# A change to a kernel

A Trainium2 kernel in Tile for eight cores. Each change is traced through the code before it is run; then its result is given, and at the end why.

## The inputs

From the reference program:

~~~python
kernel_name = 'mk_prb_d1_jaxref_r8_b42707'
_drawn_inputs = setup_float32
def setup_float32(seed: int=0):
    np.random.seed(seed)
    _w = jnp.asarray
    def _L0_attn_setup():
        import jax, jax.numpy as jnp
        import numpy as np
        B, T, D, R = (4, 256, 128, 32)
        key = jax.random.key(0)
        kx, ku = jax.random.split(key)
        x = jax.random.normal(kx, (B, T, D), dtype=jnp.float32)
        U = jax.random.normal(ku, (D, R), dtype=jnp.float32) * 0.05
        return {'x': x, 'U': U}
    _L0_attn_in = _L0_attn_setup()
    def _L0_ffn_setup():
        import jax, jax.numpy as jnp
        import numpy as np
        B, S, H = (4, 256, 128)
        E, K = (8, 2)
        I_R, I_S = (4 * H, 8 * H)
        CAP_FACTOR = 1.25
        SCALE = 1.0
        key = jax.random.key(0)
        ks = jax.random.split(key, 9)
        std = 0.02
        return {'x': jax.random.normal(ks[0], (B, S, H), jnp.float32), 'router_w': std * jax.random.normal(ks[1], (E, H), jnp.float32), 'rg': std * jax.random.normal(ks[2], (E, H, I_R), jnp.float32), 'ru': std * jax.random.normal(ks[3], (E, H, I_R), jnp.float32), 'rd': std * jax.random.normal(ks[4], (E, I_R, H), jnp.float32), 'sg': std * jax.random.normal(ks[5], (H, I_S), jnp.float32), 'su': std * jax.random.normal(ks[6], (H, I_S), jnp.float32), 'sd': std * jax.random.normal(ks[7], (I_S, H), jnp.float32)}
    _L0_ffn_in = _L0_ffn_setup()
    _d = {'L0_attn_x': _L0_attn_in['x'], 'L0_attn_U': _L0_attn_in['U'], 'L0_ffn_router_w': _L0_ffn_in['router_w'], 'L0_ffn_rg': _L0_ffn_in['rg'], 'L0_ffn_ru': _L0_ffn_in['ru'], 'L0_ffn_rd': _L0_ffn_in['rd'], 'L0_ffn_sg': _L0_ffn_in['sg'], 'L0_ffn_su': _L0_ffn_in['su'], 'L0_ffn_sd': _L0_ffn_in['sd']}
    _x0 = _d['L0_attn_x']
    _d['L0_attn_x'] = jax.random.normal(jax.random.fold_in(jax.random.key(0), 1), (4, 512, 128), dtype=_x0.dtype)
    del _x0
    return _d
def setup_float32(seed=0):
    import zlib
    import numpy as np
    out = dict(_drawn_inputs(seed))
    spreads = {}
    factors = {'L0_attn_U': 8.0,
     'L0_ffn_router_w': 8.0,
     'L0_ffn_rg': 8.0,
     'L0_ffn_ru': 8.0,
     'L0_ffn_rd': 8.0,
     'L0_ffn_sg': 6.802,
     'L0_ffn_su': 6.762,
     'L0_ffn_sd': 6.765}
    for name, (base, spread) in spreads.items():
        noise = np.random.default_rng([zlib.crc32(name.encode()), seed]).standard_normal(out[name].shape)
        drawn = base * np.exp(spread * noise) if base else spread * noise
        out[name] = jnp.asarray(drawn.astype(out[name].dtype))
    for name, factor in factors.items():
        out[name] = (out[name] * factor).astype(out[name].dtype)
    return out
def setup_inputs():
    return {k: jnp.asarray(v).astype(jnp.bfloat16) for k, v in setup_float32(0).items()}
~~~

## The kernel

This version passes the check below.

~~~python
import concourse.bass as bass
from concourse import mybir
A = mybir.AluOpType
F = mybir.ActivationFunctionType
AX = mybir.AxisListType
BF = mybir.dt.bfloat16
FH = mybir.dt.float16
FP = mybir.dt.float32
ENG = mybir.EngineType
CAP = 320
CHUNKS = [(0, 128), (128, 128), (256, 64)]
BIG = 512.0
OFFMAX = 400.0
LN_EPS = 1e-5
RMS_EPS = 1.1920928955078125e-07
NR = 130
def input_shard_spec():
    return {
        "L0_attn_x": (("core_a", "core_b"), "hbm", None),
        "L0_ffn_rg": (("core_a", "core_b", "hbm"), None, None),
        "L0_ffn_ru": (("core_a", "core_b", "hbm"), None, None),
        "L0_ffn_rd": (("core_a", "core_b", "hbm"), None, None),
    }
def kernel(tc, ins, outs):
    nc = tc.nc
    with (
        tc.sbuf_pool(name="sb", bufs=1) as sb,
        tc.psum_pool(name="ps", bufs=1) as ps,
        tc.manual_schedule(engines={ENG.PE, ENG.Activation, ENG.DVE, ENG.Pool, ENG.SP}),
    ):
        body(tc, nc, sb, ps, ins, outs)
def body(tc, nc, sb, ps, ins, outs):
    V, G, T, SC = nc.vector, nc.gpsimd, nc.tensor, nc.scalar
    x_d = ins["L0_attn_x"][:, :, :].rearrange("a t h -> (a t) h")
    out_d = outs[0][:, :, :].flatten_outer_dims().rearrange("(r p i) h -> p r (i h)", r=8, i=2)
    def S(shape, dtype, name):
        return sb.tile(shape, dtype, name=name)
    def P(shape, dtype, name, tag, bufs):
        return ps.tile(shape, dtype, name=name, tag=tag, bufs=bufs)
    x = S([128, 2, 128], BF, "x")
    nc.sync.dma_start(out=x[:], in_=x_d.rearrange("(i p) h -> p i h", i=2))
    SC.preload_act_table(F.Silu)
    rw = S([8, 128], BF, "rw")
    SC.dma_start(out=rw[:], in_=ins["L0_ffn_router_w"][:, :])
    sg = S([128, 1024], BF, "sg")
    nc.sync.dma_start(out=sg[:], in_=ins["L0_ffn_sg"][:, :])
    su = S([128, 1024], BF, "su")
    nc.sync.dma_start(out=su[:], in_=ins["L0_ffn_su"][:, :])
    u = S([128, 128], BF, "u")
    nc.sync.dma_start(out=u[:, 0:32], in_=ins["L0_attn_U"][:, :])
    rga = S([128, 512], BF, "rga")
    rgb = S([128, 512], BF, "rgb")
    rua = S([128, 512], BF, "rua")
    rub = S([128, 512], BF, "rub")
    for ta, tb, name in ((rga, rgb, "L0_ffn_rg"), (rua, rub, "L0_ffn_ru")):
        src = ins[name][:, :, :].rearrange("e h i -> h (e i)")
        nc.sync.dma_start(out=ta[1:128, :], in_=src[0:127, :])
        nc.sync.dma_start(out=ta[0:1, :], in_=src[127:128, :])
        nc.sync.dma_start(out=tb[:], in_=src[127:128, :].to_broadcast([128, 512]))
    rd = S([128, 4, 128], BF, "rd")
    sd = S([128, 8, 128], BF, "sd")
    xr = S([128, 2, 128], BF, "xr")
    ones_b = S([128, 128], BF, "ones_b")
    V.memset(ones_b[:], 1.0)
    wz = S([128, 512], BF, "wz")
    V.memset(wz[:], 0.0)
    pid_v = V.partition_id()
    ident = S([128, 128], BF, "ident")
    G.affine_select(out=ident[:], in_=ones_b[:], pattern=[[-1, 128]], compare_op=A.is_equal,
                    fill=0.0, base=0, channel_multiplier=1)
    tri_i = S([128, 128], BF, "tri_i")
    G.affine_select(out=tri_i[:], in_=ones_b[:], pattern=[[1, 128]], compare_op=A.is_ge,
                    fill=0.0, base=0, channel_multiplier=-1)
    nhalf = S([128, 4], FP, "nhalf")
    G.memset(nhalf[:], -0.5)
    iota_c = S([128, 128, 8], BF, "iota_c")
    G.iota(iota_c[:], [[1, 128], [0, 8]], base=1, channel_multiplier=0,
           allow_small_or_imprecise_dtypes=True)
    cidx = S([128, 3], FP, "cidx")
    G.iota(cidx[:], [[128, 3]], base=int(BIG) + 1, channel_multiplier=1,
           allow_small_or_imprecise_dtypes=True)
    identh = S([128, 128], FH, "identh")
    G.tensor_copy(identh[:], ident[:])
    rmask = S([128, 32], FP, "rmask")
    V.memset(rmask[:, 0:16], 1.0)
    V.memset(rmask[:, 16:32], 0.0)
    zero16 = S([128, 16], FP, "zero16")
    V.memset(zero16[:], 0.0)
    offs = S([128, 17], FP, "offs")
    V.memset(offs[:, 0:1], 0.0)
    nones = S([32, 128], FP, "nones")
    V.memset(nones[:], 0.0)
    for c in (32, 64, 96):
        V.memset(nones[:, c:c + 1], -0.5)
    kq = S([128, 256], BF, "kq")
    qt = S([97, 256], BF, "qt")
    pwarm = P([128, 512], FP, "pwarm", "b", 1)
    def warm(n, cols=128):
        for _ in range(n):
            T.matmul(pwarm[:, 0:cols], lhsT=ones_b[:], rhs=wz[:, 0:cols], start=True, stop=True)
    msg = S([128, 32], BF, "msg")
    msg_all = S([128, 8, 32], BF, "msg_all")
    xw = S([128, 2 * NR + 16], BF, "xw")
    xw_all = S([128, 8, 2 * NR + 16], BF, "xw_all")
    xn = xw[:, 0:2 * NR].rearrange("p (i f) -> p i f", i=2)
    xn_all = xw_all[:, :, 0:2 * NR].rearrange("p r (i f) -> p r i f", i=2)
    kq_all = S([128, 8, 256], BF, "kq_all")
    eo = [S([n, 128], BF, f"eo{k}") for k, (_, n) in enumerate(CHUNKS)]
    eo_all = [S([n, 8, 128], BF, f"eo_all{k}") for k, (_, n) in enumerate(CHUNKS)]
    fin = S([128, 256], BF, "fin")
    fin_all = S([128, 8, 256], BF, "fin_all")
    V.memset(xn[:, :, 0:1], 0.0)
    V.memset(xn[:, :, 129:130], 1.0)
    V.memset(u[:, 32:128], 0.0)
    V.memset(qt[0:64, :], 0.0)
    V.memset(qt[64:97, :], 1.0)
    pid_t = T.partition_id()
    warm(2, 384)
    warm(1, 256)
    shared = [msg_all[:], xw_all[:], kq_all[:]] + [t[:] for t in eo_all] + [fin_all[:]]
    with tc.collective(replica_groups=[list(range(8))], shared_outs=shared, sems=8) as cc:
        s_msg, s_xa, s_xb, s_kq, s_e0, s_e1, s_e2, s_fin = cc.sems
        s_e = [s_e0, s_e1, s_e2]
        pid_g = G.partition_id()
        def bcast(dst, src, sem):
            n = cc.remote_dma_broadcast_einops(dst, src, remote_sem=sem, repeat="R p f -> S p R f")
            cc.wait_inc(sem, n, acquire=[dst])
        pxt = P([128, 2, 128], BF, "pxt", "sm", 2)
        for i in range(2):
            T.transpose(pxt[:, i], x[:, i], ident[:])
        prw = P([128, 8], BF, "prw", "sm", 2)
        T.transpose(prw[:], rw[:], ident[0:8, 0:8])
        xt = S([128, 2, 128], BF, "xt")
        rwt = S([128, 8], BF, "rwt")
        SC.copy(xt[:], pxt[:])
        SC.copy(rwt[:], prw[:])
        warm(5)
        st = S([128, 2, 6], FP, "st")
        mv = S([128, 2, 2], FP, "mv")
        for i in range(2):
            V.bn_stats(st[:, i], x[:, i])
        for i in range(2):
            V.bn_aggr(mv[:, i], st[:, i])
        pv = S([128, 4], FP, "pv")
        V.tensor_scalar(pv[:, 0:2], mv[:, :, 1], LN_EPS, None, A.add)
        V.tensor_scalar(pv[:, 2:4], mv[:, :, 1], 1.0 + RMS_EPS, RMS_EPS * LN_EPS, A.mult, A.add)
        rs = S([128, 4], FP, "rs")
        G.tensor_tensor(rs[:], pv[:], nhalf[:], A.pow)
        pws = P([128, 8], FP, "pws", "sm", 2)
        T.matmul(pws[:], lhsT=ones_b[:], rhs=rwt[:], start=True, stop=True)
        pl = P([128, 2, 8], FP, "pl", "a", 1)
        for i in range(2):
            T.matmul(pl[:, i], lhsT=xt[:, i], rhs=rwt[:], start=True, stop=True)
        warm(9)
        corr = S([128, 2, 8], FP, "corr")
        V.tensor_tensor(corr[:], pws[:].unsqueeze(1).to_broadcast([128, 2, 8]),
                        mv[:, :, 0:1].to_broadcast([128, 2, 8]), A.mult)
        lg = S([128, 2, 8], FP, "lg")
        m8 = S([128, 2, 8], FP, "m8")
        V.tensor_tensor(lg[:], pl[:], corr[:], A.subtract)
        for i in range(2):
            V.max(m8[:, i], lg[:, i])
        sel = S([128, 2, 8], BF, "sel")
        V.tensor_tensor(sel[:], lg[:], m8[:, :, 1:2].to_broadcast([128, 2, 8]), A.is_ge)
        pp = P([128, 2, 8], FP, "pp", "sm", 2)
        T.matmul(pp[:], lhsT=tri_i[:], rhs=sel[:], start=True, stop=True)
        pc = P([128, 16], FP, "pc", "a", 1)
        T.matmul(pc[:], lhsT=ones_b[:], rhs=sel[:].rearrange("p i e -> p (i e)"), start=True, stop=True)
        warm(2)
        sm = S([128, 2], FP, "sm")
        zb = S([128, 2], FP, "zb")
        V.tensor_tensor(sm[:], m8[:, :, 0], m8[:, :, 1], A.add)
        V.scalar_tensor_tensor(zb[:], sm[:], -0.5, rs[:, 2:4], A.mult, A.mult)
        th = S([128, 2, 8], FP, "th")
        for i in range(2):
            SC.activation(th[:, i], lg[:, i], F.Tanh, scale=rs[:, 2 + i:3 + i], bias=zb[:, i:i + 1])
        V.tensor_tensor(msg[:, 0:16].rearrange("p (i e) -> p i e", i=2), pp[:], sel[:], A.mult)
        V.tensor_copy(msg[:, 16:32], pc[:])
        bcast(msg_all[:], msg[:], s_msg)
        V.tensor_scalar(xn[:, 0, 1:129], x[:, 0], mv[:, 0, 0:1], rs[:, 0:1], A.subtract, A.mult)
        bcast(xw_all[:, :, 0:NR], xw[:, 0:NR], s_xa)
        V.tensor_scalar(xn[:, 1, 1:129], x[:, 1], mv[:, 1, 0:1], rs[:, 1:2], A.subtract, A.mult)
        V.tensor_scalar(xw[:, 2 * NR:], th[:].rearrange("p i e -> p (i e)"), 0.5, 0.5, A.mult, A.add)
        bcast(xw_all[:, :, NR:], xw[:, NR:], s_xb)
        qbig = S([128, 2, 8], FP, "qbig")
        V.scalar_tensor_tensor(qbig[:], pp[:], BIG, sel[:], A.add, A.mult)
        pxn = P([128, 2, 128], BF, "pxn", "sm", 2)
        for i in range(2):
            T.transpose(pxn[:, i], xn[:, i, 1:129], ident[:])
        warm(2)
        xnt = S([128, 256], BF, "xnt")
        SC.copy(xnt[:], pxn[:].rearrange("p i t -> p (i t)"))
        hs = S([128, 8, 256], BF, "hs")
        sgs = S([128, 8, 256], BF, "sgs")
        pus, pgs = [], []
        def shared_mm(c, tags=(("gu", 4), ("gu", 4))):
            pg = P([128, 2, 256], FP, f"pg{c}", *tags[0])
            pu = P([128, 2, 256], FP, f"pu{c}", *tags[1])
            pgs.append(pg)
            pus.append(pu)
            for j in range(2):
                T.matmul(pg[:, j], lhsT=sg[:, 2 * c + j::8], rhs=xnt[:], start=True, stop=True)
            for j in range(2):
                T.matmul(pu[:, j], lhsT=su[:, 2 * c + j::8], rhs=xnt[:], start=True, stop=True)
        def shared_silu(c):
            SC.activation(sgs[:, 2 * c:2 * c + 2], pgs[c][:], F.Silu)
            if c < 2:
                sus = S([128, 2, 256], BF, f"sus{c}")
                SC.copy(sus[:], pus[c][:])
                pus[c] = sus
        def shared_mult(c, eng):
            eng.tensor_tensor(hs[:, 2 * c:2 * c + 2], sgs[:, 2 * c:2 * c + 2], pus[c][:], A.mult)
        py = P([128, 256], FP, "py", "sm", 2)
        T.matmul(py[:], lhsT=u[:], rhs=xnt[:], start=True, stop=True)
        shared_mm(0)
        SC.copy(kq[0:32], py[0:32])
        shared_silu(0)
        shared_mm(1)
        qc = S([128, 2, 8, 2], BF, "qc")
        for j in (1, 0):
            V.tensor_copy(qc[:, j], msg_all[:].rearrange("p r (k i e) -> p k r i e", k=2, i=2)[:, j, :, :, bass.ds(pid_v, 1)]
                          .rearrange("p r i o -> p r (i o)"))
        V.tensor_tensor_scan(offs[:, 1:17], qc[:, 1].rearrange("p r i -> p (r i)"), zero16[:], 0.0, A.add, A.add)
        offi = S([128, 16], mybir.dt.int32, "offi")
        V.tensor_scalar(offi[:], offs[:, 0:16], float(CAP), None, A.min)
        oh = S([128, 128, 16], BF, "oh")
        for h in range(2):
            V.tensor_tensor(oh[:, :, 8 * h:8 * h + 8], iota_c[:],
                            qc[:, 0, 4 * h:4 * h + 4].rearrange("p r i -> p (r i)").unsqueeze(1).to_broadcast([128, 128, 8]),
                            A.is_equal)
        _, first = nc.values_load_multi_w_load_instructions(
            offi[0:1, :], engines=(ENG.PE,), min_val=0, max_val=CAP,
            skip_runtime_bounds_check_because="sums of counts, capped by the min above")
        own = S([128, 8, 16], FP, "own")
        G.tensor_tensor(own[:].rearrange("p e (r i) -> p e r i", i=2),
                        msg_all[:].rearrange("p r (k i e) -> p k e r i", k=2, i=2)[:, 1],
                        rmask[:, bass.ds(16 - 2 * pid_g, 16)].rearrange("p (r i) -> p r i", i=2)
                        .unsqueeze(1).to_broadcast([128, 8, 8, 2]), A.mult)
        ysq = S([32, 256], FP, "ysq")
        G.tensor_tensor(ysq[:], kq[0:32], kq[0:32], A.mult)
        rgd = S([128, 512], BF, "rgd")
        rud = S([128, 512], BF, "rud")
        G.tensor_tensor(rgd[:], rga[:], rgb[:], A.subtract)
        V.tensor_copy(xn_all[:, :, :, 0], xw_all[:, :, 2 * NR:].rearrange("p r (i e) -> p r i e", i=2)
                      [:, :, :, bass.ds(pid_v, 1)].rearrange("p r i o -> p r (i o)"))
        offo = S([128, 2, 8], FP, "offo")
        V.tensor_reduce(offo[:, 0], own[:], AX.X, A.add)
        V.tensor_tensor(rud[:], rua[:], rub[:], A.subtract)
        V.tensor_tensor(offo[:, 1], offo[:, 0], msg[:, 16:24], A.add)
        gpos = S([128, 2, 8], FH, "gpos")
        pn = P([128, 256], FP, "pn", "sm", 2)
        T.matmul(pn[:], lhsT=u[:], rhs=xnt[:], start=True, stop=False)
        shared_silu(1)
        SC.dma_start(out=rd[:], in_=ins["L0_ffn_rd"][:, :, :].rearrange("e (p k) h -> p (e k) h", k=4))
        SC.dma_start(out=sd[:], in_=ins["L0_ffn_sd"][:, :].rearrange("(p k) h -> p k h", k=8))
        SC.dma_start(out=xr[:], in_=x_d.rearrange("(p i) h -> p i h", i=2))
        pg2 = P([128, 2, 256], FP, "pg2", "gu", 4)
        for j in range(2):
            T.matmul(pg2[:, j], lhsT=sg[:, 4 + j::8], rhs=xnt[:], start=True, stop=True)
        T.matmul(pn[:], lhsT=nones[:], rhs=ysq[:], start=False, stop=True)
        SC.copy(kq[:], pn[:])
        V.tensor_tensor(kq[96:97, :], pn[96:97, :], kq[96:97, :], A.subtract)
        V.scalar_tensor_tensor(gpos[:], offo[:], OFFMAX, qbig[:], A.min, A.add)
        shared_mult(0, G)
        G.tensor_copy(qt[0:33], kq[0:33])
        G.memset(kq[32:33, :], 1.0)
        bcast(kq_all[0:97], kq[0:97], s_kq)
        shared_mult(1, G)
        SC.activation(sgs[:, 4:6], pg2[:], F.Silu)
        pxg = P([128, 512], FP, "pxg", "sm", 2)
        T.matmul(pxg[:], lhsT=ones_b[:], rhs=wz[:], start=True, stop=False)
        posb = S([128, 8, 2, 128], FH, "posb")
        pbs = {}
        def pos_mm(e2, tag):
            pb = P([128, 2, 2, 128], FP, f"pb{e2}", tag, 1)
            pbs[e2] = pb
            for j in range(2):
                for i in range(2):
                    e = e2 * 2 + j
                    T.matmul(pb[:, j, i], lhsT=gpos[:, i, e:e + 1].to_broadcast([128, 128]), rhs=identh[:], start=True, stop=True)
        def pos_copy(e2):
            SC.copy(posb[:, 2 * e2:2 * e2 + 2], pbs[e2][:])
        for t in range(16):
            T.matmul(pxg[:, bass.ds(first[t], 128)], lhsT=xn_all[:, t // 2, t % 2, 0:128], rhs=oh[:, :, t],
                     start=False, stop=(t == 15))
        pu2 = P([128, 2, 256], FP, "pu2", "gu", 4)
        for j in range(2):
            T.matmul(pu2[:, j], lhsT=su[:, 4 + j::8], rhs=xnt[:], start=True, stop=True)
        pgs.append(pg2)
        pus.append(pu2)
        shared_mm(3, (("a", 1), ("b", 1)))
        xgt = S([128, CAP], BF, "xgt")
        SC.copy(xgt[:, 0:128], pxg[:, 0:128])
        V.tensor_copy(xgt[:, 128:320], pxg[:, 128:320])
        shared_mult(2, V)
        shared_silu(3)
        shared_mult(3, V)
        eg = [S([128, 4, n], BF, f"eg{k}") for k, (_, n) in enumerate(CHUNKS)]
        eh = [S([128, 4, n], BF, f"eh{k}") for k, (_, n) in enumerate(CHUNKS)]
        wv = S([128, 3], FP, "wv")
        pe, peg, peu = [None] * 3, [None] * 3, [None] * 3
        def gate_up(k):
            c0, n = CHUNKS[k]
            peg[k] = P([128, 4, n], FP, f"peg{k}", "gu", 4)
            peu[k] = P([128, 4, n], FP, f"peu{k}", "gu", 4)
            for j in range(4):
                T.matmul(peg[k][:, j], lhsT=rgd[:, j::4], rhs=xgt[:, c0:c0 + n], start=True, stop=True)
            for j in range(4):
                T.matmul(peu[k][:, j], lhsT=rud[:, j::4], rhs=xgt[:, c0:c0 + n], start=True, stop=True)
        def silu_mult(k):
            SC.activation(eg[k][:], peg[k][:], F.Silu)
            V.tensor_tensor(eh[k][:], eg[k][:], peu[k][:], A.mult)
        def weights():
            pw = P([128, 3], FP, "pw", "sm", 2)
            for k, (c0, n) in enumerate(CHUNKS):
                T.matmul(pw[0:n, k:k + 1], lhsT=xgt[:, c0:c0 + n], rhs=ident[:, 0:1], start=True, stop=True)
            V.tensor_copy(wv[:, 0:2], pw[:, 0:2])
            V.tensor_copy(wv[0:64, 2:3], pw[0:64, 2:3])
        def down(k):
            n = CHUNKS[k][1]
            pe[k] = P([n, 128], FP, f"pe{k}", "sm", 2)
            for j in range(4):
                T.matmul(pe[k][:], lhsT=eh[k][:, j], rhs=rd[:, j], start=(j == 0), stop=(j == 3))
        def send(k):
            n = CHUNKS[k][1]
            V.tensor_scalar(eo[k][:], pe[k][:], wv[0:n, k:k + 1], None, A.mult)
            bcast(eo_all[k][:], eo[k][:], s_e[k])
        gk = [S([n, 8, 256], BF, f"g{k}") for k, (_, n) in enumerate(CHUNKS)]
        def combine_onehot(k, h):
            n = CHUNKS[k][1]
            a, b = 4 * h, 4 * h + 4
            V.tensor_scalar(gk[k][:, a:b].rearrange("p e t -> p (e t)"), posb[0:n, a:b].rearrange("p e i t -> p (e i t)"),
                            cidx[0:n, k:k + 1], None, A.is_equal)
        gate_up(0)
        weights()
        gate_up(1)
        silu_mult(0)
        pos_mm(0, "a")
        silu_mult(1)
        pos_copy(0)
        down(0)
        send(0)
        pos_mm(1, "b")
        gate_up(2)
        silu_mult(2)
        pos_copy(1)
        pos_mm(2, "a")
        down(1)
        send(1)
        pos_copy(2)
        pos_mm(3, "b")
        down(2)
        send(2)
        pos_copy(3)
        kb = (pid_t // 2) * 2
        pr = S([128, 4, 256], BF, "pr")
        for c in range(2):
            psc = P([128, 2, 256], FP, f"psc{c}", "gu", 4)
            for j in range(2):
                T.matmul(psc[:, j], lhsT=kq_all[0:97, bass.ds(kb + c, 1), j * 128:(j + 1) * 128].rearrange("p r t -> p (r t)"),
                         rhs=qt[:], start=True, stop=True)
            SC.activation(pr[:, 2 * c:2 * c + 2], psc[:], F.Exp, scale=2.0)
        for k, h in ((0, 0), (1, 0), (0, 1), (1, 1), (2, 0), (2, 1)):
            combine_onehot(k, h)
        po = [P([128, 128], FP, "po0", "a", 1), P([128, 128], FP, "po1", "b", 1)]
        for i in range(2):
            for k in range(8):
                T.matmul(po[i][:], lhsT=hs[:, k, i::2], rhs=sd[:, k], start=(k == 0), stop=False)
        def combine(k):
            for i in range(2):
                for e in range(8):
                    T.matmul(po[i][:], lhsT=gk[k][:, e, i::2], rhs=eo_all[k][:, e], start=False, stop=(k == 2 and e == 7))
        combine(0)
        base = S([128, 2, 128], FP, "base")
        rinv = S([128, 2], FP, "rinv")
        for i in range(2):
            pav = P([128, 129], FP, f"pav{i}", "sm", 2)
            for j in range(4):
                T.matmul(pav[:], lhsT=pr[:, j, i::2],
                         rhs=xn_all[:, bass.ds(kb + j // 2, 1), j % 2, 1:130].rearrange("p r h -> p (r h)"),
                         start=(j == 0), stop=(j == 3))
            V.reciprocal(rinv[:, i:i + 1], pav[:, 128:129])
            V.scalar_tensor_tensor(base[:, i], pav[:, 0:128], rinv[:, i:i + 1], xr[:, i], A.mult, A.add)
        combine(1)
        combine(2)
        for i in range(2):
            V.tensor_tensor(fin[:, i * 128:(i + 1) * 128], base[:, i], po[i][:], A.add)
        bcast(fin_all[:], fin[:], s_fin)
    nc.sync.dma_start(out=out_d, in_=fin_all[:])
~~~

## The check

Each version is built for the chip and then run in the instruction-level simulator with its race detector on. The run must end, and the outputs must be finite and agree with the reference within bounds. A version can fail by a data race, a semaphore race, a deadlock, NaN or inf, wrong values, a read of memory that it has not written, or a refusal by the build. The simulator fills memory that was never written with NaN and refuses most reads of bytes that still belong to an earlier tile. Tile gives a tile its slot at its first write; tiles of one tag take their slots in the order in which the code first writes them, while other ready work may be reordered; a deadlock over slots is found when the kernel is built.

## Change 1, to the kernel above

~~~diff
--- before.py
+++ after.py
@@ -204,7 +204,7 @@
                 T.matmul(pu[:, j], lhsT=su[:, 2 * c + j::8], rhs=xnt[:], start=True, stop=True)
         def shared_silu(c):
             SC.activation(sgs[:, 2 * c:2 * c + 2], pgs[c][:], F.Silu)
-            if c < 2:
+            if c == 0:
                 sus = S([128, 2, 256], BF, f"sus{c}")
                 SC.copy(sus[:], pus[c][:])
                 pus[c] = sus
@@ -231,48 +231,57 @@
         _, first = nc.values_load_multi_w_load_instructions(
             offi[0:1, :], engines=(ENG.PE,), min_val=0, max_val=CAP,
             skip_runtime_bounds_check_because="sums of counts, capped by the min above")
+        pn = P([128, 256], FP, "pn", "sm", 2)
+        T.matmul(pn[:], lhsT=u[:], rhs=xnt[:], start=True, stop=False)
+        ysq = S([32, 256], FP, "ysq")
+        G.tensor_tensor(ysq[:], kq[0:32], kq[0:32], A.mult)
+        pg2 = P([128, 2, 256], FP, "pg2", "gu", 4)
+        pu2 = P([128, 2, 256], FP, "pu2", "gu", 4)
+        pg3 = P([128, 2, 256], FP, "pg3", "a", 1)
+        pu3 = P([128, 2, 256], FP, "pu3", "b", 1)
+        pgs += [pg2, pg3]
+        pus += [pu2, pu3]
+        rest = [(pg3, sg, 6), (pg3, sg, 7), (pu3, su, 6), (pu3, su, 7), (pg2, sg, 4), (pg2, sg, 5), (pu2, su, 4), (pu2, su, 5)]
+        def rest_mm():
+            t, wt, k = rest.pop(0)
+            T.matmul(t[:, k % 2], lhsT=wt[:, k::8], rhs=xnt[:], start=True, stop=True)
+        rest_mm()
+        rest_mm()
+        T.matmul(pn[:], lhsT=nones[:], rhs=ysq[:], start=False, stop=True)
         own = S([128, 8, 16], FP, "own")
         G.tensor_tensor(own[:].rearrange("p e (r i) -> p e r i", i=2),
                         msg_all[:].rearrange("p r (k i e) -> p k e r i", k=2, i=2)[:, 1],
                         rmask[:, bass.ds(16 - 2 * pid_g, 16)].rearrange("p (r i) -> p r i", i=2)
                         .unsqueeze(1).to_broadcast([128, 8, 8, 2]), A.mult)
-        ysq = S([32, 256], FP, "ysq")
-        G.tensor_tensor(ysq[:], kq[0:32], kq[0:32], A.mult)
         rgd = S([128, 512], BF, "rgd")
         rud = S([128, 512], BF, "rud")
         G.tensor_tensor(rgd[:], rga[:], rgb[:], A.subtract)
         V.tensor_copy(xn_all[:, :, :, 0], xw_all[:, :, 2 * NR:].rearrange("p r (i e) -> p r i e", i=2)
                       [:, :, :, bass.ds(pid_v, 1)].rearrange("p r i o -> p r (i o)"))
+        V.tensor_tensor(rud[:], rua[:], rub[:], A.subtract)
         offo = S([128, 2, 8], FP, "offo")
         V.tensor_reduce(offo[:, 0], own[:], AX.X, A.add)
-        V.tensor_tensor(rud[:], rua[:], rub[:], A.subtract)
-        V.tensor_tensor(offo[:, 1], offo[:, 0], msg[:, 16:24], A.add)
         gpos = S([128, 2, 8], FH, "gpos")
-        pn = P([128, 256], FP, "pn", "sm", 2)
-        T.matmul(pn[:], lhsT=u[:], rhs=xnt[:], start=True, stop=False)
         shared_silu(1)
         SC.dma_start(out=rd[:], in_=ins["L0_ffn_rd"][:, :, :].rearrange("e (p k) h -> p (e k) h", k=4))
         SC.dma_start(out=sd[:], in_=ins["L0_ffn_sd"][:, :].rearrange("(p k) h -> p k h", k=8))
         SC.dma_start(out=xr[:], in_=x_d.rearrange("(p i) h -> p i h", i=2))
-        pg2 = P([128, 2, 256], FP, "pg2", "gu", 4)
-        for j in range(2):
-            T.matmul(pg2[:, j], lhsT=sg[:, 4 + j::8], rhs=xnt[:], start=True, stop=True)
-        T.matmul(pn[:], lhsT=nones[:], rhs=ysq[:], start=False, stop=True)
         SC.copy(kq[:], pn[:])
+        shared_mult(1, V)
+        V.tensor_tensor(offo[:, 1], offo[:, 0], msg[:, 16:24], A.add)
         V.tensor_tensor(kq[96:97, :], pn[96:97, :], kq[96:97, :], A.subtract)
         V.scalar_tensor_tensor(gpos[:], offo[:], OFFMAX, qbig[:], A.min, A.add)
-        shared_mult(0, G)
         G.tensor_copy(qt[0:33], kq[0:33])
         G.memset(kq[32:33, :], 1.0)
         bcast(kq_all[0:97], kq[0:97], s_kq)
-        shared_mult(1, G)
-        SC.activation(sgs[:, 4:6], pg2[:], F.Silu)
+        shared_mult(0, G)
+        shared_silu(3)
         pxg = P([128, 512], FP, "pxg", "sm", 2)
         T.matmul(pxg[:], lhsT=ones_b[:], rhs=wz[:], start=True, stop=False)
         posb = S([128, 8, 2, 128], FH, "posb")
         pbs = {}
         def pos_mm(e2, tag):
-            pb = P([128, 2, 2, 128], FP, f"pb{e2}", tag, 1)
+            pb = P([128, 2, 2, 128], FP, f"pb{e2}", *tag)
             pbs[e2] = pb
             for j in range(2):
                 for i in range(2):
@@ -283,18 +292,14 @@
         for t in range(16):
             T.matmul(pxg[:, bass.ds(first[t], 128)], lhsT=xn_all[:, t // 2, t % 2, 0:128], rhs=oh[:, :, t],
                      start=False, stop=(t == 15))
-        pu2 = P([128, 2, 256], FP, "pu2", "gu", 4)
-        for j in range(2):
-            T.matmul(pu2[:, j], lhsT=su[:, 4 + j::8], rhs=xnt[:], start=True, stop=True)
-        pgs.append(pg2)
-        pus.append(pu2)
-        shared_mm(3, (("a", 1), ("b", 1)))
+            if t % 2 == 1 and rest:
+                rest_mm()
+        shared_silu(2)
+        shared_mult(3, V)
         xgt = S([128, CAP], BF, "xgt")
         SC.copy(xgt[:, 0:128], pxg[:, 0:128])
         V.tensor_copy(xgt[:, 128:320], pxg[:, 128:320])
         shared_mult(2, V)
-        shared_silu(3)
-        shared_mult(3, V)
         eg = [S([128, 4, n], BF, f"eg{k}") for k, (_, n) in enumerate(CHUNKS)]
         eh = [S([128, 4, n], BF, f"eh{k}") for k, (_, n) in enumerate(CHUNKS)]
         wv = S([128, 3], FP, "wv")
@@ -331,24 +336,31 @@
             a, b = 4 * h, 4 * h + 4
             V.tensor_scalar(gk[k][:, a:b].rearrange("p e t -> p (e t)"), posb[0:n, a:b].rearrange("p e i t -> p (e i t)"),
                             cidx[0:n, k:k + 1], None, A.is_equal)
+        po = P([128, 2, 128], FP, "po", "a", 1)
+        def shared_down(i):
+            for k in range(8):
+                T.matmul(po[:, i], lhsT=hs[:, k, i::2], rhs=sd[:, k], start=False, stop=False)
+        pos_mm(0, ("b", 1))
         gate_up(0)
         weights()
+        T.matmul(po[:].rearrange("p i h -> p (i h)"), lhsT=ones_b[:], rhs=wz[:, 0:256], start=True, stop=False)
         gate_up(1)
+        pos_copy(0)
         silu_mult(0)
-        pos_mm(0, "a")
+        pos_mm(1, ("b", 1))
+        pos_copy(1)
         silu_mult(1)
-        pos_copy(0)
         down(0)
         send(0)
-        pos_mm(1, "b")
         gate_up(2)
         silu_mult(2)
-        pos_copy(1)
-        pos_mm(2, "a")
+        pos_mm(2, ("b", 1))
+        pos_copy(2)
+        shared_down(0)
         down(1)
         send(1)
-        pos_copy(2)
-        pos_mm(3, "b")
+        pos_mm(3, ("b", 1))
+        shared_down(1)
         down(2)
         send(2)
         pos_copy(3)
@@ -362,14 +374,10 @@
             SC.activation(pr[:, 2 * c:2 * c + 2], psc[:], F.Exp, scale=2.0)
         for k, h in ((0, 0), (1, 0), (0, 1), (1, 1), (2, 0), (2, 1)):
             combine_onehot(k, h)
-        po = [P([128, 128], FP, "po0", "a", 1), P([128, 128], FP, "po1", "b", 1)]
-        for i in range(2):
-            for k in range(8):
-                T.matmul(po[i][:], lhsT=hs[:, k, i::2], rhs=sd[:, k], start=(k == 0), stop=False)
         def combine(k):
             for i in range(2):
                 for e in range(8):
-                    T.matmul(po[i][:], lhsT=gk[k][:, e, i::2], rhs=eo_all[k][:, e], start=False, stop=(k == 2 and e == 7))
+                    T.matmul(po[:, i], lhsT=gk[k][:, e, i::2], rhs=eo_all[k][:, e], start=False, stop=(k == 2 and i == 1 and e == 7))
         combine(0)
         base = S([128, 2, 128], FP, "base")
         rinv = S([128, 2], FP, "rinv")
@@ -384,6 +392,6 @@
         combine(1)
         combine(2)
         for i in range(2):
-            V.tensor_tensor(fin[:, i * 128:(i + 1) * 128], base[:, i], po[i][:], A.add)
+            V.tensor_tensor(fin[:, i * 128:(i + 1) * 128], base[:, i], po[:, i], A.add)
         bcast(fin_all[:], fin[:], s_fin)
     nc.sync.dma_start(out=out_d, in_=fin_all[:])
~~~

### Trace

1. Hunks in order.
 - `shared_silu`: the SBUF copy `sus{c}` is now made only for c=0, so `pus[1]` stays the PSUM tile pu1.
 - Middle block: pn and ysq move up. pg2, pu2 ("gu"), pg3 ("a") and pu3 ("b") are created early and filled by `rest_mm`. `own` and `rud` shift. `shared_mult(1, V)` replaces the G form, and `shared_mult(0, G)` moves behind the kq broadcast. `shared_silu(3)` comes early.
 - Scatter loop: a `rest_mm()` runs after odd t. Then come `shared_silu(2)` and `shared_mult(3, V)`.
 - Tail: one `po` [128,2,128] on "a" replaces po0/po1. It is zeroed by a matmul, then receives `shared_down`. Every pb uses "b".
 - `combine` and the fin add index `po[:, i]`.

2. Does `rest` fill every tile before it is read? It has eight entries. Two pops before the loop write pg3 from sg 6 and 7, at halves 6%2=0 and 7%2=1. Loop pops: t=1 pu3[0], t=3 pu3[1], t=5 pg2[0], t=7 pg2[1], t=9 pu2[0], t=11 pu2[1]. At t=13 and 15 `rest` is empty and the guard stops the call. `shared_silu(3)` reads pg3, which is complete before the loop. `shared_silu(2)` and the two multiplies are traced after the loop. The offsets 2c+j are 4,5 for c=2 and 6,7 for c=3, as `shared_mm` would give.

3. List indices: `shared_mm(0)` and `shared_mm(1)` append entries 0 and 1; `pgs += [pg2, pg3]` and `pus += [pu2, pu3]` add 2 and 3. `pus[0]` becomes sus0 at `shared_silu(0)`. `pus[1]` is pu1 in PSUM.

4. Is any PSUM operand handed to Pool? `shared_mult(0, G)` takes sgs and sus0, both SBUF. `shared_mult(1, V)` takes sgs (SBUF) and pu1 (PSUM), a single PSUM tensor input. The Trainium skill's PSUM page bars GpSimd from PSUM and limits VectorE to one PSUM tensor input. Both lines obey this.

5. "gu" slots by first write: pg0 s0, pu0 s1, pg1 s2, pu1 s3, pg2 s0, pu2 s1, peg0 s2, peu0 s3, peg1 s0, peu1 s1, peg2 s2, peu2 s3, psc0 s0, psc1 s1. pg2 at t=5 needs `silu(0)`; pu2 at t=9 needs the sus0 copy. Both sit early on ACT and depend only on `shared_mm(0)`. peu0 needs pu1 freed, now by `shared_mult(1, V)`. That waits for `silu(1)`, placed on ACT before the kq copy, and only needs `shared_mm(1)`. peg1 needs `silu(2)`, and peu1 needs `shared_mult(2, V)`; these need t=7, t=11 and the xgt copies, all earlier on PE than `gate_up`. No wait points forward.

6. "sm" slots: py s1, pn s0, pxg s1, pw s0, pe0 s1, pe1 s0, pe2 s1, pav0 s0, pav1 s1. pn takes the slot of pxn, released by the xnt copy. pxg needs the py read `SC.copy(kq[0:32], py[0:32])`. pw needs the kq row-96 subtract. pe0 needs both xgt copies. All are upstream.

7. "a" and "b": pg3 follows pc, whose reader is the msg copy before the broadcast. po follows pg3, freed by `shared_silu(3)`. pu3 follows pwarm, which has only PE writes. pb0 follows pu3, freed by `shared_mult(3, V)`. On V that multiply sits after gpos and before `V.tensor_copy(xgt[:, 128:320]`; it needs `silu(3)` and pu3 from t=1,3. pos_mm(0) also needs gpos, earlier still on V.

8. Does the single "b" buffer lock PE against ACT? PE order: pos_mm(0), gate_up(0), weights, po zero, gate_up(1), pos_mm(1), down(0), gate_up(2), pos_mm(2), shared_down(0), down(1), pos_mm(3), shared_down(1), down(2). ACT order: pos_copy(0), silu 0, pos_copy(1), silu 1, silu 2, pos_copy(2), pos_copy(3).
 - pos_mm(1) waits for pos_copy(0), which needs only pos_mm(0).
 - silu 1 waits behind pos_copy(1), which needs pos_mm(1), ahead of down(0) on PE.
 - pos_mm(2) waits for pos_copy(1); pos_copy(2) needs pos_mm(2). pos_mm(3) waits for pos_copy(2), and pos_copy(3) is last.
 - down(0) needs eh0, whose V multiply follows silu 0. send(0) is behind the second V multiply, which needs silu 1 and hence pos_mm(1), already on PE before down(0).
 The chain always runs backwards in program order.

9. pn moved behind the PE register loads: could the loads need pn? offi comes from offs, qc and msg_all; none uses pn. The second pn matmul waits for ysq on Pool, ysq for the kq copy of py on ACT. Pool now does ysq before `own`, and the kq copy depends on py only. Later `SC.copy(kq[:], pn[:])` overwrites kq after ysq read it, which the tracked dependency orders. Between the two pn matmuls the pg3 writes go to another bank with their own start, so pn's written bits survive.

10. pxg stays open while `rest_mm` runs start=True matmuls. Those clear bits only in the banks of "a", "b" and "gu"; pxg is in "sm". The accumulated sum is untouched.

11. po: is accumulation right with no start on either half? `T.matmul(po[:].rearrange("p i h -> p (i h)"), lhsT=ones_b[:], rhs=wz[:, 0:256], start=True, stop=False)` writes zero to all 256 columns on 128 partitions and sets their bits. Everything afterwards has start=False, so the two halves share one bank without clearing each other. Two starts in that bank would have lost data; here there is one. For half 0 no matmul has stop=True; po's one stop is on the last `combine` matmul, for half 1, and on hardware the skill measures `last_mm` as having no effect.

12. The final reads: `po[:, 0]` could be read by V while PE still writes `po[:, 1]` in the same bank during combine(2). This collision is the sharp one. The fin adds are traced after all combine matmuls, and Tile serializes same-bank accesses of two engines within a tensor, so the i=0 read waits for the last PE write as well. The pxg copies, ACT 0:128 and V 128:320 in one bank, come under the same tracking.

13. hs coverage for `shared_down`: rows 0:2 by mult 0 (G), 2:4 by mult 1, 4:6 by mult 2, 6:8 by mult 3; all traced before. Mult 0 behind the kq broadcast on Pool only delays it; even a Pool wait there needs only every core's kq, which does not depend on hs. sd is loaded by the ACT queue DMA earlier. The sums per half are 8 shared products plus 24 combine products, as before.

14. SBUF: sus1 disappears and no SBUF tile is added. PSUM stays 4+2+1+1 = 8 banks. `P(..., *tag)` receives ("b", 1), a matching argument count. po is 1 KiB, inside a bank.

15. Weighing: no fault found. The riskiest new access is the half-bank read of `po[:, i]` beside the other half's accumulation, closed by the fin loop coming after `combine(2)` together with per-bank dependencies; next is the single "b" buffer, closed by the PE and ACT orders of step 8. The forecast is that the version passes.

Verdict before the run: it passes the check (chance of passing: 87 in 100).

### Result

The version passed the check.

## Why change 1 passed

A near version read memory that it had not written, or went out of bounds:

~~~text
concourse.bass_interp.WorkerFailure: Worker process crashed during simulation: 1 (exit code 1), 2 (exit code 1), 3 (exit code 1), 4 (exit code 1), 5 (exit code 1), 6 (exit code 1), 7 (exit code 1), 8 (exit code 1)
Worker 1 raised RuntimeError: Attempt to read data for psum tensor pg2_334 (id: 15) accessed memory that's potentially conflicting with
- pg0_272 (line 39, id: 10)
(The other workers' errors are in this exception's `raised`, and on stderr.)
~~~

From that version to this one:

~~~diff
--- before.py
+++ after.py
@@ -277,5 +277,4 @@
         shared_mult(0, G)
         shared_silu(3)
-        shared_silu(2)
         pxg = P([128, 512], FP, "pxg", "sm", 2)
         T.matmul(pxg[:], lhsT=ones_b[:], rhs=wz[:], start=True, stop=False)
@@ -296,4 +295,5 @@
             if t % 2 == 1 and rest:
                 rest_mm()
+        shared_silu(2)
         shared_mult(3, V)
         xgt = S([128, CAP], BF, "xgt")
~~~

The version holds because every reader is traced after the matmuls that fill its PSUM tile. The easiest place to lose this is pg2. `rest` holds eight entries: two are popped before the scatter loop (pg3), then six at t=1, 3, 5, 7, 9 and 11. pg2 is filled at t=5 and t=7, pu2 at t=9 and t=11. `shared_silu(2)`, the only reader of pg2, stands after the loop and so follows both writes.

In the near version the same line stood after `shared_silu(3)`, ahead of the loop. pg3 was already full there, so `shared_silu(3)` was sound, but pg2 had no write yet although its `P(...)` call had run. The message names pg2 as read and pg0 as conflicting. Both map to slot 0 of "gu": pg0, pu0, pg1 and pu1 take the four slots and pg2 reuses the first. The message does not name the instruction; it is the Silu, since nothing else reads pg2.

The rule comes from the check's text: a tile gets its slot at its first write, and most reads of bytes still belonging to an earlier tile are refused. In straight code such as this, a tracked dependency ties a read only to writes traced before it.

The near version differs only in that line's place. No run on a chip is shown.

The trace in hindsight. The forecast was right. Step 2 decided it: it ran the pops by hand and put `shared_silu(2)` after t=7. Step 15 nevertheless ranked the `po[:, i]` read as riskiest and left the pg2 order out.

Step 9 is false in "pn moved behind the PE register loads": pn already stood after `values_load_multi_w_load_instructions` before the change and only moved nearer to it. Step 10 is false in naming "a" among the banks cleared while pxg is open: both pg3 matmuls precede pxg's start, so the six remaining pops touch only "b" and "gu". Step 5 is false in placing the xgt copies "on PE": `SC.copy` and `V.tensor_copy` run on ACT and V, although both are traced before `gate_up(0)`.

The pass settles, for the simulator, the doubts about the single "b" buffer, the shared po bank and Pool's operands.

To carry over. When matmuls are moved into a list popped inside a loop, count the pops and check that each tile's reader is traced after the pop that completes it; creating the tile earlier gives it no slot.
